# A change to a kernel

A Trainium2 kernel in raw Bass. Each change is traced through the code before it is run; then its result is given, and at the end why.

## The inputs

From the reference program:

~~~python
kernel_name = 'mk_xattn_ffn_d2_seqx_r4_46dfd6'
~~~

The reference program's inputs, by name, type and shape:

~~~text
x: float32 [2, 1024, 256]
ctx_768: float32 [2, 77, 192]
L0_xattn_Wq: float32 [256, 1024]
L0_xattn_Wk: float32 [192, 1024]
L0_xattn_Wv: float32 [192, 1024]
L0_xattn_Wo: float32 [1024, 256]
L0_xattn_bo: float32 [256]
L0_xattn_q_down: float32 [256, 32]
L0_xattn_q_up: float32 [32, 1024]
L0_xattn_q_alpha: float32 [1]
L0_xattn_k_down: float32 [192, 32]
L0_xattn_k_up: float32 [32, 1024]
L0_xattn_k_alpha: float32 [1]
L0_xattn_v_down: float32 [192, 32]
L0_xattn_v_up: float32 [32, 1024]
L0_xattn_v_alpha: float32 [1]
L0_xattn_o_down: float32 [1024, 32]
L0_xattn_o_up: float32 [32, 256]
L0_xattn_o_alpha: float32 [1]
L0_xattn_Wk_ipa: float32 [192, 1024]
L0_xattn_Wv_ipa: float32 [192, 1024]
L0_ffn_Wr1: float32 [256, 64]
L0_ffn_br1: float32 [64]
L0_ffn_Wr2: float32 [64, 8]
L0_ffn_br2: float32 [8]
L0_ffn_Ws1: float32 [256, 1024]
L0_ffn_bs1: float32 [1024]
L0_ffn_Ws2: float32 [1024, 256]
L0_ffn_bs2: float32 [256]
L0_ffn_We1: float32 [8, 256, 1024]
L0_ffn_be1: float32 [8, 1024]
L0_ffn_We2: float32 [8, 1024, 256]
L0_ffn_be2: float32 [8, 256]
L1_xattn_Wq: float32 [256, 256]
L1_xattn_bq: float32 [256]
L1_xattn_Wk: float32 [256, 192]
L1_xattn_bk: float32 [256]
L1_xattn_Wv: float32 [256, 192]
L1_xattn_bv: float32 [256]
L1_xattn_Wo: float32 [256, 256]
L1_xattn_bo: float32 [256]
L1_ffn_router_w: float32 [256, 8]
L1_ffn_w_in: float32 [8, 256, 256]
L1_ffn_b_in: float32 [8, 256]
L1_ffn_w_out: float32 [8, 256, 256]
L1_ffn_b_out: float32 [8, 256]
~~~

## The kernel

This version passes the check below. Parts that the changes do not touch are left out, as marked.

~~~python
# ... lines 1 to 3 stand in the diff
FP = mybir.dt.float32
FR = mybir.dt.float32r
I32 = mybir.dt.int32
ALU = mybir.AluOpType
ACT = mybir.ActivationFunctionType
AX = mybir.AxisListType
P = 128
NB, SEQ, D = 2, 1024, 256
TOK = NB * SEQ
NT = TOK // P
DK = D // P
KEYS, IPA, DC = 77, 4, 192
# ... lines 16 to 21 stand in the diff
LOW = 32
SPLIT = LOW + 1
class Layer:
    def __init__(self, n, heads, dh, segments, lora, hid, shared, func):
        self.n, self.heads, self.dh, self.segments = n, heads, dh, segments
        self.lora, self.hid, self.shared, self.func = lora, hid, shared, func
        self.scale = dh ** -0.5
        self.by_head = len(segments) == 1
        self.hp = P // dh
        self.groups = heads // self.hp
# ... lines 32 to 41 left out
        self.tiles = ROUTED + self.sh_tiles
LAYERS = [
    Layer(0, 16, 64, [(0, KEYS - IPA), (KEYS - IPA, KEYS)], True, 1024, True, ACT.Silu),
    Layer(1, 8, 32, [(0, KEYS)], False, 256, False, ACT.Gelu_apprx_tanh),
]
class Shared:
    pass
def wait(eng, sem, value):
    if not isinstance(value, int) or value > 0:
        eng.wait_ge(sem, value)
# ... lines 52 to 58 left out
class Prepare:
    def __init__(self, nc, g, x, sem):
        self.nc, self.g, self.x = nc, g, x
        self.s_x, self.s_c, self.s_st = sem("prep_x_loaded"), sem("prep_const"), sem("prep_stats")
        self.s_zf = sem("prep_zero_tile")
    def load(self, sp):
# ... lines 65 to 73 stand in the diff
        gp.memset(g.before[:], 1.0).then_inc(self.s_c, 1)
        gp.memset(g.ones[:], 1.0).then_inc(self.s_c, 1)
        pool.wait_ge(self.s_c, 3)
        gp.affine_select(out=g.ident[:], in_=g.ident[:], compare_op=ALU.not_equal, fill=1.0,
                         base=0, pattern=[[-1, P]], channel_multiplier=1).then_inc(self.s_c, 1)
        gp.affine_select(out=g.before[:], in_=g.before[:], compare_op=ALU.is_gt, fill=0.0,
                         base=0, pattern=[[1, P]], channel_multiplier=-1).then_inc(self.s_c, 1)
        gp.iota(g.iota_e[:], pattern=[[0, NT], [1, E]], base=0, channel_multiplier=0,
                allow_small_or_imprecise_dtypes=True).then_inc(self.s_c, 1)
        gp.iota(g.iota_thr[:], pattern=[[0, E], [ST, TOK // ST]], base=0, channel_multiplier=0,
# ... lines 84 to 90 stand in the diff
    def tile_statistics(self, dve, t):
        if t == 0:
            dve.wait_ge(self.s_x, 16)
        self.nc.vector.bn_stats(self.g.stats[:, t, :], self.g.X[:, t, :]).then_inc(self.s_st, 1)
# ... lines 95 to 101 left out
class InverseDeviation:
    def __init__(self, nc, g, sem, tag):
        self.nc, self.g = nc, g
        self.s_v, self.s_q, self.s_r = sem(tag + "_var_eps"), sem(tag + "_sqrt"), sem(tag + "_chain")
# ... lines 106 to 108 left out
    def dve(self, dve):
# ... lines 110 to 114 left out
        v.tensor_tensor(g.sq[:], g.rstd[:], g.rstd[:], ALU.mult).then_inc(s_r, 1)
        dve.wait_ge(s_r, 2)
        v.tensor_tensor(g.sq[:], g.sq[:], g.ve[:], ALU.mult).then_inc(s_r, 1)
        dve.wait_ge(s_r, 3)
        v.tensor_scalar(g.sq[:], g.sq[:], -0.5, 1.5, ALU.mult, ALU.add).then_inc(s_r, 1)
# ... lines 120 to 130 stand in the diff
    s_kv, s_bd = sem(T + "kv"), sem(T + "block_diagonal")
# ... lines 132 to 134 left out
    s_r = sem(T + "rows")
    G, n, hp, dh = L.groups, L.n_g, L.hp, L.dh
    HD = L.heads * dh
    org = KEYS - IPA
    KA = min(DK, 512 // n)
# ... lines 140 to 170 stand in the diff
        ps_u = pb("ps_u", [P, 2, 512])
# ... lines 172 to 174 left out
        base = [sum(L.win[:gi]) for gi in range(G)]
# ... lines 176 to 178 left out
        def first_head(eng):
            keys = L.segments[0][1]
            eng.memset(head0[:, 0:keys], 1.0).then_inc(s_zero, 1)
            eng.memset(head0[:, keys:], 0.0).then_inc(s_zero, 1)
# ... lines 183 to 189 stand in the diff
                    prepare.load(sp)
                if prepare:
                    prepare.zero_slots(sp)
                if before:
                    before.sync(sp)
# ... lines 195 to 201 stand in the diff
                        for k in range(CK):
                            last = nc.tensor.matmul(ps_u[0:RANK, i, 0:NB * KEYS], down[:, k, :], c[:, k], start=k == 0, stop=k == CK - 1)
                        last.then_inc(s_lk, 1)
                def keys_values(gi):
                    wait(pe, s_bd, gi - 1)
# ... lines 207 to 213 stand in the diff
                            parts.append((up[:, gs], low[:, i]))
# ... lines 215 to 224 left out
                for gi in range(G):
                    gs = slice(gi * P, gi * P + P)
                    if L.lora:
                        for r, (up, down) in enumerate(((qu, qd), (od, ou))):
                            wait(pe, s_u_sb, gi * n_u + r - 1)
                            nc.tensor.matmul(ps_u[:, r, 0:D], up[:, gs], down[:], start=True, stop=True).then_inc(s_u, 1)
# ... lines 231 to 237 stand in the diff
                            wait(pe, s_u_sb, gi * n_u + b - 1)
# ... lines 239 to 261 left out
            def _(pool):
                if prepare:
                    prepare.constants(pool)
# ... lines 265 to 280 stand in the diff
                    nc.vector.memset(vbd[:], 0.0).then_inc(s_zero, 1)
                    prepare.ones(dve)
                    dve.wait_ge(s_al, 1)
                    dve.wait_ge(s_lq, 16 * len(loads_lq))
# ... lines 285 to 301 left out
                def add_tile():
                    if added[0] < NT:
                        if before:
                            before.add(dve, added[0])
                        else:
# ... lines 307 to 317 stand in the diff
                            dve.wait_ge(s_u, gi * n_u + r + 1)
                            nc.vector.tensor_tensor(dst[:, gi, :], dst[:, gi, :], ps_u[:, r, 0:D], ALU.add).then_inc(s_u_sb, 1)
                    if gi + 2 < G:
                        block_diagonal(gi + 2)
                    if not L.lora:
                        for b in range(NB):
# ... lines 324 to 327 left out
                            nc.vector.tensor_tensor(g.row[LOW:SPLIT, b, gi * n:(gi + 1) * n], ps_u[0:1, u % 2, 0:n],
                                                    g.row[0:1, b, gi * n:(gi + 1) * n], ALU.subtract).then_inc(s_u_sb, 1)
                    for j, (b, k0) in enumerate(a_items):
                        a = gi * len(a_items) + j
                        dve.wait_ge(s_ahi, a + 1)
# ... lines 333 to 339 stand in the diff
                        deviation.dve(dve)
                for i, (b, ch, nch) in enumerate(b_items):
                    dve.wait_ge(s_bhi, i + 1)
                    nc.vector.tensor_tensor(g.Bl[L.n][:, b, ch:ch + nch, :], ps_b[:, i % 2, 0:nch, :],
# ... lines 344 to 349 stand in the diff
            @block.scalar
            def _(act):
# ... lines 352 to 370 left out
    T = f"at{L.n}_"
    s_xn, s_xt, s_xhi, s_xlo = sem(T + "xn"), sem(T + "x_transposed"), sem(T + "x_high"), sem(T + "x_low")
# ... lines 373 to 375 left out
    s_o, s_res, s_bn, s_pad, s_aggr = sem(T + "out"), sem(T + "residual"), sem(T + "bn"), sem(T + "pad"), sem(T + "aggr")
    H, NS, CH = L.heads, len(L.segments), L.chunks
    with ExitStack() as ctx:
        sb = lambda name, shape, dt=FP: ctx.enter_context(nc.sbuf_tensor(T + name, shape, dt))
        pb = lambda name, shape: ctx.enter_context(nc.psum_tensor(T + name, shape, FP))
        xn = sb("xn", [P, 2, D])
# ... lines 382 to 399 left out
        def steps(eng, body, cuts):
            for lo, hi in cuts:
                if hi - lo < 4:
                    for t in range(lo, hi):
                        body(t, t % 2)
                else:
                    with eng.Fori(lo, hi - 1, 2) as i:
                        body(i, lo % 2)
                        body(i + 1, (lo + 1) % 2)
# ... lines 409 to 551 left out
            def _(pool):
                def step(t, q):
                    wait(pool, s_inv, t + 1)
                    e = pr[:, q, 0:L.cols].rearrange("p (h j) -> p h j", h=H)
                    for i, (j0, j1) in enumerate(L.segments):
                        last = nc.gpsimd.tensor_tensor(e[:, :, j0:j1], e[:, :, j0:j1],
                                                       inv[:, :, i:i + 1].to_broadcast([P, H, j1 - j0]), ALU.mult)
                    last.then_inc(s_pn, 1)
                with pool.Fori(0, NT - 1, 2) as i:
                    step(i, 0)
                    step(i + 1, 1)
def allocate(nc, ctx, sem):
    sb = lambda name, shape, dt=FP: ctx.enter_context(nc.sbuf_tensor(name, shape, dt))
    g = Shared()
    g.X = sb("X", [P, NT, D])
    g.stats, g.mv = sb("stats", [P, NT, 6]), sb("mean_var", [P, NT, 2])
    g.ve, g.sq, g.rstd = sb("var_eps", [P, NT]), sb("deviation", [P, NT]), sb("rstd", [P, NT])
    g.ident, g.before, g.ones = sb("ident", [P, P]), sb("before", [P, P]), sb("ones", [P, P])
# ... lines 570 to 579 stand in the diff
    sb = lambda name, shape: ctx.enter_context(nc.sbuf_tensor(f"{name}{L.n}", shape, FR))
# ... lines 581 to 583 left out
        g.row = sb("row", [P, NB, L.cols])
class Chain:
    def __init__(self, nc, sem, T):
        self.nc, self.sem, self.done = nc, sem(T + "chain"), 0
    def link(self, dve, ins):
        self.done += 1
        ins.then_inc(self.sem, 1)
        dve.wait_ge(self.sem, self.done)
    def prefix(self, dve, bufs, n):
        v, src, to, d = self.nc.vector, bufs[0], 1, 1
# ... lines 594 to 602 left out
    link = lambda ins: chain.link(dve, ins)
# ... lines 604 to 611 left out
        link(v.scalar_tensor_tensor(out=b.tmp[:], in0=b.eq[:], scalar=-float(E), in1=b.far[:], op0=ALU.mult, op1=ALU.add))
# ... lines 613 to 615 left out
    link(v.scalar_tensor_tensor(out=b.pro2[:], in0=b.is1[:], scalar=-4.0, in1=b.pro[:], op0=ALU.mult, op1=ALU.add))
    choose(b.pro2, b.p2, b.i2, b.is2)
class Dense:
    CT = 4
    def __init__(self, nc, ctx, g, L, w, sem):
        self.nc, self.g, self.L, self.w, self.sem = nc, g, L, w, sem
        T = self.T = "d_"
        sb = lambda name, shape, dt=FP: ctx.enter_context(nc.sbuf_tensor(T + name, shape, dt))
# ... lines 624 to 630 left out
        self.ex, self.wt = sb("ex", [P, NT, E]), sb("wt", [P, NT, E])
# ... lines 632 to 635 left out
    def load(self, sp, e):
        q = e % 2
        wait(sp, self.s_w1l, e - 1)
        sp.dma_start(self.w1s[:, q, :], self.w["w1"][e]).then_inc(self.s_w1d[q], 16)
        wait(sp, self.s_w2l, e - 1)
        sp.dma_start(self.w2s[:, q, :], self.w["w2"][e]).then_inc(self.s_w2d[q], 16)
        wait(sp, self.s_h, self.L.m1 * self.NC * (e - 1))
        sp.dma_start(self.b1s[:, q, :], self.w["b1"][e]).then_inc(self.s_b1d[q], 16)
# ... lines 644 to 658 left out
        nc, g, sem, T, CT, NC = self.nc, self.g, self.sem, self.T, self.CT, self.NC
# ... lines 660 to 662 left out
        s_w, s_rh, s_rl = sem(T + "router_loaded"), sem(T + "router_high"), sem(T + "router_low")
        s_xn, s_t = sem(T + "xn"), sem(T + "transposed")
        s_xh, s_xl = sem(T + "x_high"), sem(T + "x_low")
# ... lines 666 to 669 left out
            xn = sb("xn", [P, NT, D])
            rt, rh, rl = sb("router", [P, DK, E]), sb("router_h", [P, DK, E], FR), sb("router_l", [P, DK, E], FR)
# ... lines 672 to 676 left out
                def _(sp):
                    sp.dma_start(rt[:], self.w["r"]).then_inc(s_w, 16)
                    for e in range(2):
                        self.load(sp, e)
                    sp.dma_start(self.b2d[:], self.w["b2d"]).then_inc(self.s_b, 16)
# ... lines 682 to 755 left out
        nc, g, L, sem, T, CT, NC = self.nc, self.g, self.L, self.sem, self.T, self.CT, self.NC
        C, M1 = CT * P, L.m1
        PAIR = 2 * NC
        xh, xl, wt, b2d = self.xh, self.xl, self.wt, self.b2d
        s_m1, s_hh, s_hl, s_m2 = (sem(T + n) for n in ("first", "hidden_high", "hidden_low", "second"))
        s_h = self.s_h
        s_x, s_wt, s_out = (sem(T + n) for n in ("added", "weights", "stored"))
# ... lines 763 to 775 left out
            def steps(eng, body):
                for r in range(PAIR):
                    body(0, r)
                with eng.Fori(1, E // 2 - 1) as i:
                    for r in range(PAIR):
                        body(i, r)
                for r in range(PAIR + 1):
                    body(E // 2 - 1, r)
            with nc.Block() as block:
                @block.sync
                def _(sp):
                    for e in range(2, E):
                        self.load(sp, e)
                    for t in range(NT):
                        sp.wait_ge(s_x, (E - 1) * NT + t + 1)
                        sp.dma_start(out[t * P:(t + 1) * P, :], g.X[:, t, :]).then_inc(s_out, 16)
                    sp.wait_ge(s_out, 16 * NT)
# ... lines 793 to 918 left out
class Route:
    def __init__(self, nc, ctx, g, m, L, w, sem):
        self.nc, self.g, self.m, self.L, self.w, self.sem = nc, g, m, L, w, sem
        T = self.T = f"r{L.n}_"
        sb = lambda name, shape, dt=FP: ctx.enter_context(nc.sbuf_tensor(T + name, shape, dt))
        t8 = lambda name: sb(name, [P, NT, E])
        t1 = lambda name: sb(name, [P, NT, 1])
        self.ex, self.pro, self.pro2, self.eq, self.tmp, self.far = (t8(n) for n in ("ex", "pro", "pro2", "eq", "tmp", "far"))
        self.is1, self.is2, self.both, self.slot = (t8(n) for n in ("is1", "is2", "both", "slot"))
        self.mx, self.sm, self.inv, self.p1, self.p2, self.i1, self.i2, self.ed, self.sf = (
            t1(n) for n in ("mx", "sm", "inv", "p1", "p2", "i1", "i2", "ed", "sf"))
# ... lines 930 to 935 stand in the diff
        self.s_k, self.s_eid = sem(T + "slots"), sem(T + "tile_experts")
    def logits(self):
        nc, g, m, L, w, sem, T = self.nc, self.g, self.m, self.L, self.w, self.sem, self.T
        s_w, s_xn, s_t, s_xt = sem(T + "weights"), sem(T + "xn"), sem(T + "transposed"), [sem(f"{T}x_copied{k}") for k in range(DK)]
        s_r1, s_relu, s_lg = sem(T + "hidden"), sem(T + "relu"), sem(T + "logits")
        deviation = InverseDeviation(nc, g, sem, T + "ln")
        CT, RH = 4, D // 4
        with ExitStack() as ctx:
# ... lines 944 to 953 left out
            with nc.Block() as block:
                @block.sync
# ... lines 956 to 961 stand in the diff
# ... lines 962 to 990 left out
                def _(act):
                    deviation.act(act)
                    nc.scalar.preload_act_table(ACT.Exp)
                    for c in range(chunks + 1):
                        if c < chunks:
                            act.wait_ge(s_t, c + 1)
                            wait(act, s_r1, c - 1)
                            nc.scalar.copy(xt[:, c % 2, 0, :], ps_x[:, c % 2, 0, :]).then_inc(s_xt[0], 1)
                        if c >= 1:
                            act.wait_ge(s_r1, c)
                            wait(act, s_lg, c - 2)
                            nc.scalar.activation(hid[:, 1 - c % 2, :], ps_r[:, 1 - c % 2, :], ACT.Relu, bias=rb1[:, 0:1]).then_inc(s_relu, 1)
                    act.wait_ge(self.chain.sem, 2)
                    nc.scalar.activation(self.ex[:], sh[:], ACT.Exp).then_inc(self.s_ex, 1)
                @block.vector
                def _(dve):
                    v = nc.vector
# ... lines 1008 to 1014 stand in the diff
# ... lines 1015 to 1026 left out
        v, g, link = self.nc.vector, self.g, self.chain.link
# ... lines 1028 to 1037 left out
    def number(self, dve, ps_c):
        v, g, m, c = self.nc.vector, self.g, self.m, self.chain
# ... lines 1040 to 1047 stand in the diff
        link(dve, v.tensor_copy(run[0][:, 1:NT, :], ps_c[:, 1, 0:NT - 1, :]))
# ... lines 1049 to 1053 left out
    def slots(self, dve):
        v, g, m, L, c = self.nc.vector, self.g, self.m, self.L, self.chain
        link, nt_e, start, past, tile_e = c.link, self.nt_e, self.start, self.past, self.tile_e
# ... lines 1057 to 1061 left out
        for i, is_it in enumerate((self.is1, self.is2)):
            link(dve, v.tensor_tensor(self.tmp[:], self.slot[:], is_it[:], ALU.mult))
            link(dve, v.tensor_reduce(self.mx[:], self.tmp[:], AX.X, ALU.add))
            v.tensor_copy(m.slots[:, i, :], self.mx[:, :, 0]).then_inc(self.s_k, 1)
        link(dve, v.tensor_tensor(past[:], ends[0:1, :, :].rearrange("p e a -> p a e").to_broadcast([1, ROUTED, E]),
                                  g.iota_tile[0:1], ALU.is_le))
        link(dve, v.tensor_reduce(tile_e[:], past[:], AX.X, ALU.add))
# ... lines 1069 to 1090 stand in the diff
# ... lines 1091 to 1093 left out
    with ExitStack() as ctx:
        sb = lambda name, shape, dt=FP: ctx.enter_context(nc.sbuf_tensor(T + name, shape, dt))
        pb = lambda name, shape: ctx.enter_context(nc.psum_tensor(T + name, shape, FP))
# ... lines 1097 to 1108 stand in the diff
        ps_c = ps_o[:, 1].rearrange("p a d -> p (a d)")[:, 0:2 * NT * E].rearrange("p (s t e) -> p s t e", s=2, t=NT)
        arrived = lambda j, q: 8 * j + (8 if q else 16)
        first = lambda a, q, k, i: a[:, q, k * L.hid + i * P:k * L.hid + (i + 1) * P]
        second = lambda a, q, i: a[:, q, i * D:(i + 1) * D]
        S = L.sh_tiles
        ROWS = ST // P
        def steps(eng, body, lo, hi, cuts=(3, J - 2)):
            for j in range(lo, cuts[0]):
                body(j, j % 2)
            for c0, c1 in zip(cuts, cuts[1:]):
                if c1 - c0 < 4:
                    for j in range(c0, c1):
                        body(j, j % 2)
                else:
                    with eng.Fori(c0, c1 - 1, 2) as i:
                        body(i, c0 % 2)
                        body(i + 1, 1 - c0 % 2)
            for j in range(cuts[-1], hi):
                body(j, j % 2)
# ... lines 1128 to 1134 left out
            nc.vector.tensor_tensor(w2l[:, q, :], w2s[:, q, :], w2h[:, q, :], ALU.subtract).then_inc(s_w2l, 1)
# ... lines 1136 to 1145 stand in the diff
                    return w[a][bass.ds(e, 1)].rearrange("a p n -> p (a n)")
                def make(shared):
                    def step(j, q):
                        static = isinstance(j, int)
                        if not static or j < J:
# ... lines 1151 to 1166 stand in the diff
# ... lines 1167 to 1170 left out
                make(True)(1, 1)
# ... lines 1172 to 1178 stand in the diff
                    static = isinstance(j, int)
                    if not static or j + 1 < J:
                        wait(pe, s_xl[1 - q], arrived(j + 1, 1 - q))
                        wait(pe, s_xlo, j)
# ... lines 1183 to 1216 left out
            def _(act):
                def make(shared):
                    def step(j, q):
# ... lines 1220 to 1226 left out
                        if not static or 0 <= j < J:
# ... lines 1228 to 1230 left out
                            for mp in range(MP):
# ... lines 1232 to 1237 left out
                                last.then_inc(s_h, 1)
# ... lines 1239 to 1250 stand in the diff
                nc.scalar.preload_act_table(L.func)
                steps(act, make(True), 0, 3, (3,))
# ... lines 1253 to 1260 stand in the diff
                    def step(j, q):
                        static = isinstance(j, int)
# ... lines 1263 to 1268 stand in the diff
                                wait(dve, s_hh, j * MP + mp + 1)
                                nc.vector.tensor_tensor(hl[:, q, MG * mp:MG * (mp + 1), :], hf[:, MG * mp:MG * (mp + 1), :],
                                                        hh[:, q, MG * mp:MG * (mp + 1), :], ALU.subtract).then_inc(s_hl, 1)
                        if not static or 1 <= j <= J:
# ... lines 1273 to 1276 left out
# ... lines 1277 to 1283 stand in the diff
# ... lines 1284 to 1286 left out
                                nc.vector.tensor_tensor(x, x, yo[:, 1 - q], ALU.add).then_inc(s_sx, 1)
# ... lines 1288 to 1291 left out
                        if not static or j + 1 < J:
                            wait(dve, s_m2, j)
                            wait(dve, s_w2d[1 - q], arrived(j + 1, 1 - q))
                            nc.vector.tensor_copy(w2h[:, 1 - q, :], w2s[:, 1 - q, :]).then_inc(s_w2h, 1)
# ... lines 1296 to 1349 stand in the diff
    with ExitStack() as ctx:
        handles = []
        def sem(name):
            handles.append(nc.alloc_semaphore(name=name))
            return handles[-1]
# ... lines 1355 to 1376 stand in the diff
                    dense.prepare()
# ... lines 1378 to 1384 left out
    rows = lambda a, p: c(a.reshape(a.shape[0] // p, p, a.shape[1]).transpose(1, 0, 2))
# ... lines 1386 to 1400 left out
    def experts(p, w1, b1, w2, b2):
        n, _, hid = w1.shape
        out[p + "w1"] = c(w1.reshape(n, DK, P, hid).transpose(0, 2, 1, 3).reshape(n, P, -1))
        out[p + "b1"] = c(b1.reshape(n, hid // P, P).transpose(0, 2, 1))
        out[p + "w2"] = c(w2.reshape(n, hid // P, P, D).transpose(0, 2, 1, 3).reshape(n, P, -1))
        out[p + "b2"] = c(b2)
# ... lines 1407 to 1413 left out
    for row in range(P):
# ... lines 1415 to 1433 left out
~~~

## The check

Each version is built for the chip and then run in the instruction-level simulator with its race detector on. The run must end, and the outputs must be finite and agree with the reference within bounds. A version can fail by a data race, a semaphore race, a deadlock, NaN or inf, wrong values, a read of memory that it has not written, or a refusal by the build. The simulator fills memory that was never written with NaN and refuses most reads of bytes that still belong to an earlier tile.

## Change 1, to the kernel above

~~~diff
--- before.py
+++ after.py
@@ -1,3 +1,4 @@
+import math
 from contextlib import ExitStack
 import concourse.bass as bass
 from concourse import mybir
@@ -16,6 +17,7 @@
 CP, CK = 96, 2
 RANK = 32
 E, TOPK = 8, 2
+TOKEN, GATE, ROW = D, D + 1, D + 2
 ST = 256
 ROUTED = (TOK * TOPK + E * (ST - 1)) // ST
 EPS = 1e-5
@@ -65,9 +67,9 @@
         sp.dma_start(self.g.X[:], self.x.rearrange("(t p) d -> p t d", p=P)).then_inc(self.s_x, 16)
     def zero_slots(self, sp):
         rows = self.g.xs.rearrange("(a p) d -> p a d", p=P)
-        sp.wait_ge(self.s_zf, 1)
+        sp.wait_ge(self.s_zf, 3)
         for a in range(0, rows.shape[1], 2):
-            sp.dma_start(rows[:, a:a + 2, :], self.g.zero[:].rearrange("p (a d) -> p a d", a=2)).then_inc(self.g.s_zeroed, 16)
+            sp.dma_start(rows[:, a:a + 2, :], self.g.zero[:]).then_inc(self.g.s_zeroed, 16)
     def constants(self, pool):
         g, gp = self.g, self.nc.gpsimd
         gp.memset(g.ident[:], 0.0).then_inc(self.s_c, 1)
@@ -84,7 +86,10 @@
                 allow_small_or_imprecise_dtypes=True).then_inc(self.s_c, 1)
         gp.iota(g.iota_tile[:], pattern=[[1, ROUTED], [0, E]], base=0, channel_multiplier=0,
                 allow_small_or_imprecise_dtypes=True).then_inc(self.s_c, 1)
-        gp.memset(g.zero[:], 0.0).then_inc(self.s_zf, 1)
+        gp.memset(g.zero[:, :, 0:D], 0.0).then_inc(self.s_zf, 1)
+        gp.memset(g.zero[:, :, GATE:ROW], 0.0).then_inc(self.s_zf, 1)
+        gp.iota(g.zero[:, :, TOKEN:GATE], pattern=[[0, 2], [1, 1]], base=TOK, channel_multiplier=1,
+                allow_small_or_imprecise_dtypes=True).then_inc(self.s_zf, 1)
     def ones(self, dve):
         dve.wait_ge(self.s_c, 8)
         self.nc.vector.tensor_copy(self.g.ones_r[:], self.g.ones[:]).then_inc(self.s_st, 1)
@@ -120,11 +125,10 @@
         dve.wait_ge(s_r, 4)
         v.tensor_tensor(g.rstd[:], g.rstd[:], g.sq[:], ALU.mult).then_inc(s_r, 1)
         dve.wait_ge(s_r, 5)
-def attention_setup(nc, g, L, w, sem, prepare, before):
+def attention_setup(nc, g, L, w, sem, prepare, before, early):
     T = f"as{L.n}_"
-    s_wq, s_lq = sem(T + "wq_wo_loaded"), sem(T + "low_rank_loaded")
+    s_lq = sem(T + "low_rank_loaded")
     deviation = InverseDeviation(nc, g, sem, T + "ln")
-    s_w, s_wk, s_wv = sem(T + "context_loaded"), sem(T + "wk_loaded"), sem(T + "wv_loaded")
     s_mask = sem(T + "context_masked")
     s_zero, s_al = sem(T + "zeroed"), sem(T + "alpha")
     s_lk, s_lk_sb = sem(T + "ctx_lora"), sem(T + "ctx_lora_copied")
@@ -140,31 +144,31 @@
     with ExitStack() as ctx:
         sb = lambda name, shape, dt=FP: ctx.enter_context(nc.sbuf_tensor(T + name, shape, dt))
         pb = lambda name, shape: ctx.enter_context(nc.psum_tensor(T + name, shape, FP))
-        c = sb("ctx", [CP, CK, NB, KEYS])
-        wk, wv = sb("wk", [CP, CK, HD]), sb("wv", [CP, CK, HD])
-        wq, wo = sb("wq", [P, G, D]), sb("wo", [P, G, D])
-        bo, head0 = sb("bo", [1, D]), sb("head0", [1, P])
-        loads, loads_k, loads_v = [(c, w["ctx"])], [(wk, w["wk"])], [(wv, w["wv"])]
-        loads_q, loads_lq = [(wq, w["wq"]), (wo, w["wo"]), (bo, w["bo"])], []
-        if L.lora:
+        if early:
+            c, wk, wv, wq, wo, bo, bq, bk, bv = (early.tiles[n] for n in ("ctx", "wk", "wv", "wq", "wo", "bo", "bq", "bk", "bv"))
+            s_w, s_wk, s_wv, s_wq = early.s_w, early.s_wk, early.s_wv, early.s_wq
+            n_w, n_wk, n_wv, n_wq = 1, 2, 2, 4
+        else:
+            c = sb("ctx", [CP, CK, NB, KEYS])
+            wk, wv = sb("wk", [CP, CK, HD]), sb("wv", [CP, CK, HD])
+            wq, wo = sb("wq", [P, G, D]), sb("wo", [P, G, D])
+            bo = sb("bo", [1, D])
+            s_w, s_wk, s_wv, s_wq = (sem(T + n) for n in ("context_loaded", "wk_loaded", "wv_loaded", "wq_wo_loaded"))
             ci = sb("ctx_ipa", [CP, CK, NB, KEYS])
-            loads.append((ci, w["ctx"]))
             wki, wvi = sb("wki", [CP, CK, HD]), sb("wvi", [CP, CK, HD])
             kd, vd = sb("kd", [CP, CK, RANK]), sb("vd", [CP, CK, RANK])
             ku, vu = sb("ku", [RANK, HD]), sb("vu", [RANK, HD])
             qu, qd = sb("qu", [RANK, HD]), sb("qd", [RANK, D])
             od, ou = sb("od", [RANK, HD]), sb("ou", [RANK, D])
             al = sb("al", [RANK, 4])
-            loads = [(kd, w["kd"]), (vd, w["vd"]), (al, w["alphas"].to_broadcast([RANK, 4]))] + loads
-            loads_k += [(ku, w["ku"]), (wki, w["wki"])]
-            loads_v += [(vu, w["vu"]), (wvi, w["wvi"])]
+            loads = [(kd, w["kd"]), (vd, w["vd"]), (al, w["alphas"].to_broadcast([RANK, 4])), (c, w["ctx"]), (ci, w["ctx"])]
+            loads_k = [(wk, w["wk"]), (ku, w["ku"]), (wki, w["wki"])]
+            loads_v = [(wv, w["wv"]), (vu, w["vu"]), (wvi, w["wvi"])]
+            loads_q = [(wq, w["wq"]), (wo, w["wo"]), (bo, w["bo"])]
             loads_lq = [(qu, w["qu"]), (qd, w["qd"]), (od, w["od"]), (ou, w["ou"])]
             low = sb("low", [RANK, 2, NB, KEYS])
-        else:
-            bq, bk, bv = sb("bq", [P, G]), sb("bk", [P, G]), sb("bv", [P, G])
-            loads_k.append((bk, w["bk"]))
-            loads_v.append((bv, w["bv"]))
-            loads_q += [(bq, w["bq"])]
+            n_w, n_wk, n_wv, n_wq = len(loads), len(loads_k), len(loads_v), len(loads_q)
+        head0 = sb("head0", [1, P])
         kbd = sb("kbd", [P, G, NB, n])
         vbd = sb("vbd", [P, NB, sum(L.win)])
         ps_kv = pb("ps_kv", [P, 2, 2, 256])
@@ -183,7 +187,8 @@
         with nc.Block() as block:
             @block.sync
             def _(sp):
-                for group, loaded in ((loads, s_w), (loads_k, s_wk), (loads_v, s_wv), (loads_lq, s_lq), (loads_q, s_wq)):
+                groups = () if early else ((loads, s_w), (loads_k, s_wk), (loads_v, s_wv), (loads_lq, s_lq), (loads_q, s_wq))
+                for group, loaded in groups:
                     for dst, src in group:
                         sp.dma_start(dst[:], src).then_inc(loaded, 16)
                 if prepare:
@@ -195,7 +200,7 @@
             n_u = 2
             @block.tensor
             def _(pe):
-                pe.wait_ge(s_w, 16 * len(loads))
+                pe.wait_ge(s_w, 16 * n_w)
                 if L.lora:
                     pe.wait_ge(s_mask, 2)
                     for i, down in enumerate((kd, vd)):
@@ -207,7 +212,7 @@
                     for i, (main, ipa, up) in enumerate(((wk, wki, ku), (wv, wvi, vu)) if L.lora else ((wk, 0, 0), (wv, 0, 0))):
                         gs = slice(gi * P, gi * P + P)
                         if gi == 0:
-                            pe.wait_ge((s_wk, s_wv)[i], 16 * len((loads_k, loads_v)[i]))
+                            pe.wait_ge((s_wk, s_wv)[i], 16 * (n_wk, n_wv)[i])
                         parts = [(main[:, k, gs], c[:, k]) for k in range(CK)]
                         if L.lora:
                             parts += [(ipa[:, k, gs], ci[:, k]) for k in range(CK)]
@@ -231,7 +236,7 @@
                     if gi + 2 < G:
                         keys_values(gi + 2)
                     if gi == 0:
-                        pe.wait_ge(s_wq, 16 * len(loads_q))
+                        pe.wait_ge(s_wq, 16 * n_wq)
                     pe.wait_ge(s_bd, gi + 1)
                     if not L.lora:
                         for b in range(NB):
@@ -265,16 +270,16 @@
                 if L.lora:
                     nc.gpsimd.memset(kbd[:], 0.0).then_inc(s_zero, 1)
                     first_head(nc.gpsimd)
-                if before:
-                    before.gather(pool)
+                if early:
+                    for zeros in (vbd[:], g.row[:].bitcast(FP)):
+                        nc.gpsimd.memset(zeros, 0.0).then_inc(s_zero, 1)
             @block.vector
             def _(dve):
                 if not L.lora:
                     first_head(nc.vector)
-                    for zeros in (kbd[:], vbd[:], g.row[:].bitcast(FP)):
-                        nc.vector.memset(zeros, 0.0).then_inc(s_zero, 1)
+                    nc.vector.memset(kbd[:], 0.0).then_inc(s_zero, 1)
                 if L.lora:
-                    dve.wait_ge(s_w, 16 * len(loads))
+                    dve.wait_ge(s_w, 16 * n_w)
                     nc.vector.memset(c[:, :, :, org:], 0.0).then_inc(s_mask, 1)
                     nc.vector.memset(ci[:, :, :, 0:org], 0.0).then_inc(s_mask, 1)
                     nc.vector.tensor_scalar(al[:], al[:], 1.0 / RANK, None, ALU.mult).then_inc(s_al, 1)
@@ -307,11 +312,11 @@
                             prepare.tile_statistics(dve, added[0])
                         added[0] += 1
                 if not L.lora:
-                    dve.wait_ge(s_wk, 16 * len(loads_k))
-                    dve.wait_ge(s_wv, 16 * len(loads_v))
+                    dve.wait_ge(s_wk, 16 * n_wk)
+                    dve.wait_ge(s_wv, 16 * n_wv)
                 block_diagonal(0)
                 block_diagonal(1)
-                dve.wait_ge(s_wq, 16 * len(loads_q))
+                dve.wait_ge(s_wq, 16 * n_wq)
                 for gi in range(G):
                     if L.lora:
                         for r, dst in enumerate((wq, wo)):
@@ -333,7 +338,7 @@
                         at = (slice(None), b, slice(k0, k0 + KA), slice(gi * n, (gi + 1) * n))
                         nc.vector.tensor_tensor(g.Al[L.n][at], half_a(a), g.Ah[L.n][at], ALU.subtract).then_inc(s_alo, 1)
                         for _ in range(KA):
-                            if before or gi > 0:
+                            if gi > 0:
                                 add_tile()
                     if prepare and gi == G - 2:
                         prepare.statistics(dve)
@@ -344,6 +349,8 @@
                                             g.Bh[L.n][:, b, ch:ch + nch, :], ALU.subtract).then_inc(s_blo, 1)
                     for _ in range(nch):
                         add_tile()
+                while added[0] < NT:
+                    add_tile()
                 if before:
                     before.statistics(dve)
                     deviation.dve(dve)
@@ -570,10 +577,10 @@
     g.ones_r = sb("ones_r", [P, P], FR)
     g.iota_e, g.iota_thr = sb("iota_e", [P, NT, E]), sb("iota_thr", [P, E, TOK // ST])
     g.s_zeroed = sem("slots_zeroed")
-    g.zero = sb("zero", [P, 2 * D])
+    g.zero = sb("zero", [P, 2, ROW])
     g.iota_tile = sb("iota_tile", [P, ROUTED, E])
-    g.xs = nc.dram_tensor("slots_in", [ROUTED * ST, D], FP, kind="Internal").ap()
-    g.ys = nc.dram_tensor("slots_out", [ROUTED * ST, D], FP, kind="Internal").ap()
+    g.xs = nc.dram_tensor("slots_in", [ROUTED * ST, ROW], FP, kind="Internal").ap()
+    g.acc = nc.dram_tensor("accumulated", [TOK + P, D], FP, kind="Internal").ap()
     g.Ah, g.Al, g.Bh, g.Bl = {}, {}, {}, {}
     return g
 def attention_operands(nc, ctx, g, L):
@@ -930,6 +937,7 @@
         self.n_e, self.nt_e, self.ends_a, self.ends_b = (sb(n, [P, E, 1]) for n in ("n_e", "nt_e", "ends_a", "ends_b"))
         self.start, self.over = sb("start", [P, 1, E]), sb("over", [P, E, TOK // ST])
         self.past, self.tile_e = sb("past", [1, ROUTED, E]), sb("tile_e", [1, ROUTED, 1])
+        self.gates = sb("gates", [P, TOPK, NT])
         self.chain = Chain(nc, sem, T)
         self.s_ex, self.s_cnt, self.s_ct = sem(T + "exp"), sem(T + "choices"), sem(T + "counted")
         self.s_sf, self.s_ed, self.s_num = sem(T + "gate_difference"), sem(T + "gate_exp"), sem(T + "numbered")
@@ -956,6 +964,10 @@
                 def _(sp):
                     for dst, src in loads:
                         sp.dma_start(dst[:], src).then_inc(s_w, 16)
+                @block.gpsimd
+                def _(pool):
+                    nc.gpsimd.iota(m.xn[:, :, TOKEN:GATE], pattern=[[P, NT], [1, 1]], base=0, channel_multiplier=1,
+                                   allow_small_or_imprecise_dtypes=True)
                 @block.tensor
                 def _(pe):
                     def transpose(c):
@@ -1008,7 +1020,7 @@
                     deviation.dve(dve)
                     def normalise(c):
                         for t in range(c * CT, (c + 1) * CT):
-                            v.tensor_scalar(m.xn[:, t, :], g.X[:, t, :], g.mv[:, t, 0:1], g.rstd[:, t:t + 1],
+                            v.tensor_scalar(m.xn[:, t, 0:D], g.X[:, t, :], g.mv[:, t, 0:1], g.rstd[:, t:t + 1],
                                             ALU.subtract, ALU.mult).then_inc(s_xn, 1)
                     normalise(0)
                     normalise(1)
@@ -1040,8 +1052,9 @@
         link = c.link
         dve.wait_ge(self.s_ed, 1)
         link(dve, v.tensor_scalar(self.sf[:], self.ed[:], 1.0, None, ALU.add))
-        link(dve, v.reciprocal(m.wt[:, 0, :], self.sf[:, :, 0]))
-        link(dve, v.tensor_tensor(m.wt[:, 1, :], m.wt[:, 0, :], self.ed[:, :, 0], ALU.mult))
+        link(dve, v.reciprocal(self.gates[:, 0, :], self.sf[:, :, 0]))
+        link(dve, v.tensor_tensor(self.gates[:, 1, :], self.gates[:, 0, :], self.ed[:, :, 0], ALU.mult))
+        link(dve, v.tensor_copy(m.xn[:, :, GATE], self.gates[:, 0, :]))
         dve.wait_ge(self.s_ct, 1)
         run = (self.pro2, self.eq, self.tmp)
         link(dve, v.memset(run[0][:, 0, :], 0.0))
@@ -1069,22 +1082,29 @@
         link(dve, v.tensor_scalar(tile_e[:], tile_e[:], float(E - 1), None, ALU.min))
         v.tensor_copy(m.eid[:, L.sh_tiles:L.tiles], tile_e[:, :, 0]).then_inc(self.s_eid, 1)
         dve.wait_ge(self.s_eid, 1)
-def scatter(nc, g, m, pool):
+def scatter(nc, g, m, router, pool, s_gate):
     pool.wait_ge(g.s_zeroed, 16 * ROUTED * ST // P // 2)
-    for t in range(NT):
-        for i in range(TOPK):
+    for i in range(TOPK):
+        pool.wait_ge(router.s_k, i + 1)
+        if i:
+            pool.wait_ge(m.s_sc, 16 * NT * i)
+            nc.gpsimd.tensor_copy(m.xn[:, :, GATE], router.gates[:, i, :]).then_inc(s_gate, 1)
+            pool.wait_ge(s_gate, i)
+        for t in range(NT):
             nc.gpsimd.indirect_dma_start(
                 out=g.xs, out_offset=bass.IndirectOffsetOnAxis(ap=m.slots[:, i, t:t + 1], axis=0),
                 in_=m.xn[:, t, :], in_offset=None).then_inc(m.s_sc, 16)
-def experts(nc, g, m, L, w, sem, router, idle):
+def experts(nc, g, m, L, w, sem, router, idle, early):
     T = f"e{L.n}_"
     s_w1d, s_w2d, s_xl = ([sem(f"{T}{n}_loaded{q}") for q in range(2)] for n in ("w1", "w2", "x"))
     s_b1, s_b2 = sem(T + "b1_loaded"), sem(T + "b2_loaded")
-    s_st = [sem(f"{T}stored{q}") for q in range(2)]
+    s_st = m.s_st = [sem(f"{T}stored{q}") for q in range(2)]
     s_w1h, s_w1l, s_w2h, s_w2l = sem(T + "w1_high"), sem(T + "w1_low"), sem(T + "w2_high"), sem(T + "w2_low")
     s_tr, s_xh, s_xlo = sem(T + "x_transposed"), sem(T + "x_high"), sem(T + "x_low")
     s_m1, s_h, s_hh, s_hl = sem(T + "first"), sem(T + "hidden"), sem(T + "hidden_high"), sem(T + "hidden_low")
     s_m2, s_ev, s_sx = sem(T + "second"), sem(T + "evacuated"), sem(T + "shared_added")
+    s_acc, s_ys, s_gate = sem(T + "shared_stored"), sem(T + "scaled"), sem(T + "second_gates")
+    yo, token, gate = m.yo, m.token, m.gate
     M1, J = L.m1, L.tiles
     MG = 2 if M1 > 2 else 1
     MP = M1 // MG
@@ -1097,12 +1117,11 @@
         w1s, w2s = sb("w1s", [P, 2, W1]), sb("w2s", [P, 2, W1])
         w1h, w1l = sb("w1h", [P, 2, W1], FR), sb("w1l", [P, 2, W1], FR)
         w2h, w2l = sb("w2h", [P, 2, W1], FR), sb("w2l", [P, 2, W1], FR)
-        xin = sb("xin", [P, 2, ST // P, D])
+        xin = sb("xin", [P, 2, ST // P, ROW])
         xh, xl = sb("xh", [P, 2, DK, ST], FR), sb("xl", [P, 2, DK, ST], FR)
         hf = sb("hf", [P, M1, ST])
         hh, hl = sb("hh", [P, 2, M1, ST], FR), sb("hl", [P, 2, M1, ST], FR)
         b1s, b2s = sb("b1s", [P, NE, M1]), sb("b2s", [P, NE, D])
-        yo = sb("yo", [P, 2, ST // P, D])
         ps_x = pb("ps_x", [P, 2, DK, ST])
         ps_h = pb("ps_h", [P, 4, 2, ST])
         ps_o = pb("ps_o", [P, 2, ST // P, D])
@@ -1136,10 +1155,20 @@
         with nc.Block() as block:
             @block.gpsimd
             def _(pool):
-                pool.wait_ge(router.s_k, TOPK)
-                scatter(nc, g, m, pool)
+                scatter(nc, g, m, router, pool, s_gate)
                 for h in idle:
                     pool.sem_clear(h)
+                pool.wait_ge(s_acc, 16 * S)
+                for n in range(ROUTED):
+                    pool.wait_ge(s_ys, n + 1)
+                    for a in range(ROWS):
+                        before = n * ROWS + a - 1
+                        if before >= 0:
+                            q = before // ROWS % 2
+                            pool.wait_ge(s_st[q], 16 * (before // ROWS // 2 * ROWS + before % ROWS + 1))
+                        nc.gpsimd.indirect_dma_start(
+                            out=g.acc, out_offset=bass.IndirectOffsetOnAxis(ap=token[:, n, a:a + 1], axis=0),
+                            in_=yo[:, n % 2, a, :], in_offset=None, compute_op=ALU.add).then_inc(s_st[n % 2], 16)
             @block.sync
             def _(sp):
                 def of(a, e):
@@ -1151,16 +1180,16 @@
                             e = expert(sp, j)
                             wait(sp, s_w1l, j - 1)
                             sp.dma_start(w1s[:, q, :], of("w1", e)).then_inc(s_w1d[q], 16)
-                            wait(sp, s_tr, j - 1)
+                            wait(sp, s_xlo, j - 1)
                             if shared:
                                 t = j * ROWS
-                                rows = m.xn[:, t:t + ROWS, :] if static else m.xn[:, bass.ds(t, ROWS), :]
+                                rows = m.xn[:, t:t + ROWS, 0:D] if static else m.xn[:, bass.ds(t, ROWS), 0:D]
                             else:
                                 if static and j == S:
                                     sp.wait_ge(m.s_sc, 16 * NT * TOPK)
                                 rows = g.xs.rearrange("(j a p) d -> j p a d", p=P, a=ROWS)
                                 rows = rows[j - S] if static else rows[bass.ds(j - S, 1)].rearrange("j p a d -> p (j a) d")
-                            sp.dma_start(xin[:, q], rows).then_inc(s_xl[q], 16)
+                            sp.dma_start(xin[:, q, :, 0:D] if shared else xin[:, q], rows).then_inc(s_xl[q], 16)
                         if not static or 1 <= j <= J:
                             e = expert(sp, j - 1)
                             wait(sp, s_w2l, j - 2)
@@ -1172,7 +1201,9 @@
                 sp.dma_start(b2s[:], w["b2"].rearrange("(a e) d -> a e d", a=1).to_broadcast([P, NE, D])).then_inc(s_b2, 16)
                 steps(sp, make(True), 2, S, (3, S - 1))
                 sp.wait_ge(router.s_eid, 1)
-                steps(sp, make(False), S, J + 1, (S + 1, J - 2))
+                make(False)(S, S % 2)
+                early.load(sp)
+                steps(sp, make(False), S + 1, J + 1, (S + 1, J - 2))
             @block.tensor
             def _(pe):
                 def step(j, q):
@@ -1239,12 +1270,22 @@
                                 wait(act, s_h, j * MP + mp + 1)
                                 wait(act, s_m2, j - 1)
                                 nc.scalar.copy(hh[:, q, MG * mp:MG * (mp + 1), :], hf[:, MG * mp:MG * (mp + 1), :]).then_inc(s_hh, 1)
-                        if not shared and (not static or j - 2 >= S):
+                        if shared and not static or static and 0 <= j - 2 < S:
+                            wait(act, s_sx, j - 1)
+                            rows = g.acc[0:TOK].rearrange("(j a p) d -> j p a d", p=P, a=ROWS)
+                            t = (j - 2) * ROWS
+                            if static:
+                                act.dma_start(rows[j - 2], g.X[:, t:t + ROWS, :]).then_inc(s_acc, 16)
+                            else:
+                                act.dma_start(rows[bass.ds(j - 2, 1)].rearrange("j p a d -> p (j a) d"),
+                                              g.X[:, bass.ds(t, ROWS), :]).then_inc(s_acc, 16)
+                        elif not static or j - 2 >= S:
                             wait(act, s_ev, j - 1)
-                            rows = g.ys.rearrange("(j a p) d -> j p a d", p=P, a=ROWS)
                             n = j - 2 - S
-                            rows = rows[n] if static else rows[bass.ds(n, 1)].rearrange("j p a d -> p (j a) d")
-                            act.dma_start(rows, yo[:, q]).then_inc(s_st[q], 16)
+                            for a in range(ROWS):
+                                last = nc.scalar.activation(yo[:, q, a, :], yo[:, q, a, :], ACT.Copy,
+                                                            scale=gate[:, n, a:a + 1] if static else gate[:, bass.ds(n, 1), a:a + 1])
+                            last.then_inc(s_ys, 1)
                     return step
                 make(True)(-1, 1)
                 router.gate(act)
@@ -1253,8 +1294,6 @@
                 act.wait_ge(router.s_eid, 1)
                 steps(act, make(True), 3, S + 1, (3, S + 1))
                 steps(act, make(False), S + 1, J + 2, (S + 3, J - 2))
-                for n in (ROUTED - 2, ROUTED - 1):
-                    act.wait_ge(s_st[n % 2], arrived(n, n % 2))
             @block.vector
             def _(dve):
                 def make(shared):
@@ -1263,6 +1302,11 @@
                         if not static or j + 1 < J:
                             low_w1(dve, j + 1, 1 - q)
                             wait(dve, s_xh, j + 2)
+                            if not shared or static and j + 1 >= S:
+                                n = j + 1 - S
+                                for dst, col in ((token, TOKEN), (gate, GATE)):
+                                    nc.vector.tensor_copy(dst[:, n, :] if static else dst[:, bass.ds(n, 1), :].rearrange("p n a -> p (n a)"),
+                                                          xin[:, 1 - q, :, col])
                             nc.vector.tensor_tensor(xl[:, 1 - q], ps_x[:, 1 - q], xh[:, 1 - q], ALU.subtract).then_inc(s_xlo, 1)
                         if not static or 0 <= j < J:
                             for mp in range(MP):
@@ -1277,7 +1321,7 @@
                             n = j - 3 - S
                             if not static or n >= 0:
                                 if not shared:
-                                    wait(dve, s_st[1 - q], arrived(n, 1 - q))
+                                    wait(dve, s_st[1 - q], ROWS * arrived(n, 1 - q))
                             nc.vector.tensor_tensor(yo[:, 1 - q], ps_o[:, 1 - q], b2s[:, bass.ds(e, 1), :].to_broadcast([P, ST // P, D]),
                                                     ALU.add).then_inc(s_ev, 1)
                             if shared:
@@ -1296,54 +1340,64 @@
                             low_w2(dve, j + 1, 1 - q)
                     return step
                 router.choose(dve)
-                steps(dve, make(True), -1, S + 1, (3, S + 1))
+                steps(dve, make(True), -1, S + 1, (3, S - 1))
                 steps(dve, make(False), S + 1, J + 1, (S + 3, J - 2))
-class Combine:
-    NBUF = 4
-    def __init__(self, nc, ctx, g, m, L, sem, out):
-        self.nc, self.g, self.m, self.L, self.out = nc, g, m, L, out
-        T = f"c{L.n}_"
-        self.s_g = [sem(f"{T}gathered{q}") for q in range(self.NBUF)]
-        self.s_f, self.s_x, self.s_bn, self.s_out = sem(T + "used"), sem(T + "x"), sem(T + "bn"), sem(T + "stored")
-        self.y = ctx.enter_context(nc.sbuf_tensor(T + "y", [P, self.NBUF, TOPK, D], FP))
-    def gather(self, pool):
-        for t in range(NT):
-            wait(pool, self.s_f, t + 1 - self.NBUF)
-            for i in range(TOPK):
-                self.nc.gpsimd.indirect_dma_start(
-                    out=self.y[:, t % self.NBUF, i, :], out_offset=None, in_=self.g.ys,
-                    in_offset=bass.IndirectOffsetOnAxis(ap=self.m.slots[:, i, t:t + 1], axis=0)).then_inc(self.s_g[t % self.NBUF], 16)
+class Reload:
+    PARTS = 4
+    def __init__(self, nc, g, m, L, sem):
+        self.nc, self.g, self.m = nc, g, m
+        T = f"l{L.n}_"
+        self.s_x = [sem(f"{T}x_loaded{i}") for i in range(self.PARTS)]
+        self.s_bn = sem(T + "bn")
     def sync(self, sp):
-        if self.out is not None:
-            for t in range(NT):
-                sp.wait_ge(self.s_f, t + 1)
-                sp.dma_start(self.out[t * P:(t + 1) * P, :], self.g.X[:, t, :]).then_inc(self.s_out, 16)
-            sp.wait_ge(self.s_out, 16 * NT)
+        for n in (ROUTED - 2, ROUTED - 1):
+            sp.wait_ge(self.m.s_st[n % 2], 16 * ST // P * (n // 2 + 1))
+        rows = self.g.acc[0:TOK].rearrange("(t p) d -> p t d", p=P)
+        each = NT // self.PARTS
+        for i, s in enumerate(self.s_x):
+            ts = slice(i * each, (i + 1) * each)
+            sp.dma_start(self.g.X[:, ts, :], rows[:, ts, :]).then_inc(s, 16)
     def add(self, dve, t):
-        v, q = self.nc.vector, t % self.NBUF
-        dve.wait_ge(self.s_g[q], 16 * TOPK * (t // self.NBUF + 1))
-        x = self.g.X[:, t, :]
-        for i in range(TOPK):
-            done, n = (self.s_f, t + 1) if i == TOPK - 1 else (self.s_x, t + 1)
-            v.scalar_tensor_tensor(out=x, in0=self.y[:, q, i, :], scalar=self.m.wt[:, i, t:t + 1],
-                                   in1=x, op0=ALU.mult, op1=ALU.add).then_inc(done, 1)
-            dve.wait_ge(done, n)
-        if self.out is None:
-            v.bn_stats(self.g.stats[:, t, :], x).then_inc(self.s_bn, 1)
+        each = NT // self.PARTS
+        if t % each == 0:
+            dve.wait_ge(self.s_x[t // each], 16)
+        self.nc.vector.bn_stats(self.g.stats[:, t, :], self.g.X[:, t, :]).then_inc(self.s_bn, 1)
     def statistics(self, dve):
         dve.wait_ge(self.s_bn, NT)
         for t in range(NT):
             last = self.nc.vector.bn_aggr(self.g.mv[:, t, :], self.g.stats[:, t, :])
         last.then_inc(self.s_bn, 1)
         dve.wait_ge(self.s_bn, NT + 1)
-def mixture(nc, g, m, L, w, sem, handles):
+class Early:
+    def __init__(self, space, w):
+        HD = LAYERS[1].heads * LAYERS[1].dh
+        G = LAYERS[1].groups
+        shapes = {"ctx": [CP, CK, NB, KEYS], "wk": [CP, CK, HD], "wv": [CP, CK, HD], "wq": [P, G, D], "wo": [P, G, D],
+                  "bo": [1, D], "bq": [P, G], "bk": [P, G], "bv": [P, G]}
+        self.w, self.tiles, at = w, {}, 0
+        for name, shape in shapes.items():
+            n = math.prod(shape[1:])
+            flat = space[0:shape[0], at:at + n]
+            dims = [f"d{i}" for i in range(len(shape) - 1)]
+            sizes = {d: size for d, size in zip(dims[1:], shape[2:])}
+            self.tiles[name] = flat.rearrange(f"p ({' '.join(dims)}) -> p {' '.join(dims)}", **sizes)
+            at += n
+    def semaphores(self, sem):
+        self.s_w, self.s_wk, self.s_wv, self.s_wq = (sem("early_" + n) for n in ("ctx", "wk", "wv", "wq_wo"))
+    def load(self, sp):
+        for names, loaded in ((("ctx",), self.s_w), (("wk", "bk"), self.s_wk), (("wv", "bv"), self.s_wv),
+                              (("wq", "wo", "bo", "bq"), self.s_wq)):
+            for name in names:
+                sp.dma_start(self.tiles[name][:], self.w[name]).then_inc(loaded, 16)
+def mixture(nc, g, m, L, w, sem, handles, early):
     with ExitStack() as ctx:
-        m.xn = ctx.enter_context(nc.sbuf_tensor(f"m{L.n}_xn", [P, NT, D], FP))
+        m.xn = m.space[:].rearrange("p (t d) -> p t d", t=NT)
         idle = [h for h in handles if h is not g.s_zeroed]
+        early.semaphores(sem)
         router = Route(nc, ctx, g, m, L, w, sem)
         router.logits()
         m.s_sc = sem(f"m{L.n}_scattered")
-        experts(nc, g, m, L, w, sem, router, idle)
+        experts(nc, g, m, L, w, sem, router, idle, early)
         for h in idle:
             nc.release_semaphore(h)
 def build(nc, t, out):
@@ -1355,22 +1409,24 @@
         g = allocate(nc, ctx, sem)
         ms = []
         for L in LAYERS:
-            sb = lambda name, shape, dt=FP: ctx.enter_context(nc.sbuf_tensor(f"m{L.n}_{name}", shape, dt))
-            m = Shared()
-            m.wt, m.slots = sb("weights", [P, TOPK, NT]), sb("slots", [P, TOPK, NT], I32)
-            m.eid = sb("tile_expert", [1, L.tiles + 1], I32)
-            ms.append(m)
+            ms.append(Shared())
         part = lambda p: {k[len(p):]: a for k, a in t.items() if k.startswith(p)}
+        weights = lambda L: {**part(f"a{L.n}_"), "ctx": t["ctx"]}
         for L, m in zip(LAYERS, ms):
             with ExitStack() as attn:
                 attention_operands(nc, attn, g, L)
-                with ExitStack() as extra:
-                    prepare = Prepare(nc, g, t["x"], sem) if L.n == 0 else None
-                    before = Combine(nc, extra, g, ms[L.n - 1], LAYERS[L.n - 1], sem, None) if L.n else None
-                    attention_setup(nc, g, L, {**part(f"a{L.n}_"), "ctx": t["ctx"]}, sem, prepare, before)
+                prepare = Prepare(nc, g, t["x"], sem) if L.n == 0 else None
+                before = Reload(nc, g, ms[L.n - 1], L, sem) if L.n else None
+                attention_setup(nc, g, L, weights(L), sem, prepare, before, early if L.n else None)
                 attention(nc, g, L, sem)
             if L.shared:
-                mixture(nc, g, m, L, part(f"m{L.n}_"), sem, handles)
+                sb = lambda name, shape, dt=FP: ctx.enter_context(nc.sbuf_tensor(f"m{L.n}_{name}", shape, dt))
+                m.slots, m.eid = sb("slots", [P, TOPK, NT], I32), sb("tile_expert", [1, L.tiles + 1], I32)
+                m.token, m.gate = sb("token", [P, ROUTED, ST // P], I32), sb("gate", [P, ROUTED, ST // P])
+                m.space = sb("xn", [P, NT * ROW])
+                m.yo = sb("yo", [P, 2, ST // P, D])
+                early = Early(m.space, weights(LAYERS[1]))
+                mixture(nc, g, m, L, part(f"m{L.n}_"), sem, handles, early)
             else:
                 with ExitStack() as last:
                     dense = Dense(nc, last, g, L, part(f"m{L.n}_"), sem)
~~~

### Trace

1. The hunks in order.
 - `TOKEN, GATE, ROW = 256, 257, 258`.
 - `zero_slots` and `constants`: `g.zero` becomes [P,2,258], and `s_zf` counts 3.
 - `attention_setup`: `early` supplies layer 1's tiles and semaphores. Zeroing of `vbd` and `g.row` moves to GpSimd. `add_tile` is skipped at gi 0, with a closing `while`.
 - `allocate`: `g.xs` rows widen to 258, `g.ys` goes, and `g.acc` [TOK+P, D] arrives.
 - Route: `gates`, an iota into `m.xn`'s token column, and a gate column copy.
 - `scatter`: two passes, with a gate rewrite between them.
 - `experts`: accumulating DMAs on Pool, X stored by ACT, gate scaling on ACT, token/gate copies on DVE, changed cuts, and `early.load`.
 - `Combine` becomes `Reload`; `Early` is added; `build` moves allocations.

2. Zero rows. Three GpSimd writes to disjoint columns each raise `s_zf`, and SP waits for 3. The iota `[[0, 2], [1, 1]], base=TOK, channel_multiplier=1` gives TOK+p. Slot rows are `(a p)`, so a padding slot on partition p names row 2048+p. Highest index is 2175; `g.acc` has 2176 rows. In bounds.

3. Are indices unique within one accumulating DMA? The Trainium skill's DMA page keeps one addend for a repeated index. 128 slots of one expert hold distinct tokens, and padding rows differ by p. Unique.

4. Scatter, i=0: `s_k` ≥ 1, then 16 DMAs. i=1: `s_k` ≥ 2 and `s_sc` ≥ 256, which only the first 16 can supply. The gate copy follows, then `s_gate` ≥ 1. SP's shared loads read only columns 0:D, so the gate rewrite overlaps nothing they read. The token iota carries no increment; its order before scatter rests on the end of the earlier Block, whose implementation is not printed.

5. SP at j=8: `wait(sp, s_xlo, 7)` covers tiles 0..6, and `s_sc` ≥ 512 covers every scatter read. Then `early.load` writes `m.space`. Does it overwrite tile 7's source, whose load is not awaited? Early takes 308+4·512+256+6 = 2618 elements. Tile 7 starts at 14·258 = 3612. Disjoint; tile 5 (from 2580) is covered by `s_xlo`. Closed.

6. DVE cuts (3, S-1) = (3,7): loop j=3..6, then static 7 and 8. At 7, n=0; at 8, n=1. `make(False)` starts at 9 with n=2 and reaches j+1=30, n=22. All 23 token/gate columns are written. They read `xin` after `s_xh` ≥ j+2. `xin` reuse now waits on `s_xlo`, whose increment follows both copies on the same FIFO engine.

7. ACT: the X store for tile 0 is at j=2, tiles 1..6 at j=3..8, tile 7 at static j=9, making 8 increments of 16. Pool waits `16 * S` = 128. `wait(act, s_sx, j - 1)` matches tile j-2. The row map (j a p) agrees with X's (t p). Scaling begins at j=10 with n=0, after `s_ev`, and by then DVE has written that gate.

8. Pool serialisation: n=0,a=1 waits s_st[0] ≥ 16; n=1,a=0 waits s_st[0] ≥ 32; n=1,a=1 waits s_st[1] ≥ 16; n=2,a=0 waits s_st[1] ≥ 32; n=2,a=1 waits s_st[0] ≥ 48. Each names exactly its predecessor, with one DMA in flight. That meets the skill's warning on accumulates beside other accesses. DVE reuse of `yo` waits 2·arrived(n): for n=0, 32. n=1 with q-slot 1 gives 2·16 = 32. Correct. `Reload.sync` waits s_st[1] ≥ 352 (11 odd tiles) and s_st[0] ≥ 384 (12 even tiles). These match the totals.

9. Who writes `g.acc` before each accumulate reads it? The name first exists in this diff, so every use is visible. Its plain writer is ACT's store through `g.acc[0:TOK]`, covering rows 0..2047. No store, memset or zeroing DMA touches rows 2048..2175. The tensor is `kind="Internal"`, so nothing is supplied from outside either.

10. Are those rows reached? There are 23·256 = 5888 slots, of which 4096 are routed; 1792 are padding. Each padding slot carries TOK+p in its token column, and Pool issues `compute_op=ALU.add` at that row. An accumulate reads its destination first. That read finds unwritten DRAM, filled with NaN. NaN plus (bias result × gate 0) is NaN, written back. The zero gate does not help: the NaN is in the destination. Every schedule meets this.

11. Does it reach an output? `Reload` reads only `g.acc[0:TOK]`, so rows 2048 and up never return to X. The NaN is confined to scratch. The harm depends on whether the check inspects a DMA's accumulated value; it names NaN "on the way".

12. Layer 1 setup. Early tiles are written under `s_w`, `s_wk`, `s_wv`, `s_wq` with 1, 2, 2, 4 loads, matching n_w..n_wq. `s_zero` still gets five increments. X is reloaded in four parts, each with its own semaphore; `add` waits at t = 0, 4, 8, 12. The `while` loop finishes 16 tiles before `statistics`.

13. Space in mixture, bytes per partition. Expert weights 98304, assuming W1 = 2048 and NE = 9; xin 4128; xh/xl 8192; hf 8192; hh/hl 32768; b1s/b2s 9504; yo 4096; X 16384; space 16512. Subtotal 198080. Statistics and constants add about 6320, and Route with m's small tiles about 7700, giving roughly 212100 of about 212,800. Growth is 672 against about 480 freed, including layer 1's m. Tight but about 200 net; unseen lines keep it from being settled.

14. Operands: ACT Copy with a [P,1] fp32 scale is an accepted pointer form. The dynamic form is [P,1,1], whose acceptance by the builder is not printed. The accumulate is issued from GpSimd, as the skill requires.

15. Ranking. The certain event is the accumulate into rows 2048..2175 of `g.acc`, never initialised, yielding NaN during the mixture. Space and the dynamic scale are only possible faults. The orderings all close. The forecast is a failure by NaN on the way, with real doubt because no output reads those rows.

Verdict before the run: it produces NaN or inf (chance of passing: 47 in 100).

### Result

The version passed the check. It also gave the right result on a Trainium2 chip.

## Why change 1 passed

A near version failed with a data race:

~~~text
RaceCondition: Single-core race (core 0)
READ(accumulated) without proper synchronization with prior op WRITE(accumulated) that updates e0_stored1 to 16, but this READ only waited on e0_stored1 >= 0. Both are SDMA packets (numbered per (queue, engine) ring, over the whole run, in the order their producers registered them): prior is packet #34 on SWDGE queue 0 (qPoolDynamic) engine 9; current is packet #35 on SWDGE queue 0 (qPoolDynamic) engine 9: same ring (engine 9), but no packet from #34 up to (not including) #35 carries DMB, and a bit on the later packet itself orders nothing before it. Remedy: DMB on the earlier packet (or one b [cut]
[cut]
~~~

From that version to this one:

~~~diff
--- before.py
+++ after.py
@@ -1162,7 +1162,9 @@
                 for n in range(ROUTED):
                     pool.wait_ge(s_ys, n + 1)
-                    if n:
-                        pool.wait_ge(s_st[1 - n % 2], ROWS * arrived(n - 1, 1 - n % 2))
                     for a in range(ROWS):
+                        before = n * ROWS + a - 1
+                        if before >= 0:
+                            q = before // ROWS % 2
+                            pool.wait_ge(s_st[q], 16 * (before // ROWS // 2 * ROWS + before % ROWS + 1))
                         nc.gpsimd.indirect_dma_start(
                             out=g.acc, out_offset=bass.IndirectOffsetOnAxis(ap=token[:, n, a:a + 1], axis=0),
@@ -1414,8 +1416,7 @@
             with ExitStack() as attn:
                 attention_operands(nc, attn, g, L)
-                if True:
-                    prepare = Prepare(nc, g, t["x"], sem) if L.n == 0 else None
-                    before = Reload(nc, g, ms[L.n - 1], L, sem) if L.n else None
-                    attention_setup(nc, g, L, weights(L), sem, prepare, before, early if L.n else None)
+                prepare = Prepare(nc, g, t["x"], sem) if L.n == 0 else None
+                before = Reload(nc, g, ms[L.n - 1], L, sem) if L.n else None
+                attention_setup(nc, g, L, weights(L), sem, prepare, before, early if L.n else None)
                 attention(nc, g, L, sem)
             if L.shared:
~~~

The weakest place is the run of accumulating DMAs into `g.acc`. Each reads its destination rows and writes them later. The skill's DMA page says nothing holds the bytes in between, and that one queue or engine does not order a DMA's read after an earlier DMA's write; only the earlier one's completion semaphore does.

The line that closes it is `pool.wait_ge(s_st[q], 16 * (before // ROWS // 2 * ROWS + before % ROWS + 1))`, placed inside the `a` loop. For n=1, a=1 it gives `before` = 2, q = 1 and a wait for 16. For n=2, a=0 it gives q = 1 and 32.

The near version waited once per tile, before the `a` loop, on the other slot's semaphore. Its a=1 DMA had no wait on its own tile's a=0 DMA. The message shows this: the prior write brings `e0_stored1` to 16, while the read waited only for 0. The pair is likely n=1, a=0 and a=1.

A routed tile serves one expert, so real tokens differ between its halves. Padding slots in both halves name row TOK+p, so those rows can collide. The lost update would likely stay in scratch rows (near version on the chip: not run).

The padding rows start unwritten, but `rows = self.g.acc[0:TOK]...` never loads them, so whatever they hold reaches no output.

The trace in hindsight. Step 15 went wrong. Step 10 says "Every schedule meets this", and step 15 turned that into a failure. It assumed that a NaN, if the unwritten rows hold one, trips the check inside a DMA accumulate. Step 11 had already found the answer: "`Reload` reads only `g.acc[0:TOK]`, so rows 2048 and up never return to X." Step 11 is wrong, however, where it says that the check names NaN "on the way": the printed check asks for finite outputs and lists "NaN or inf" without those words. The code gives `g.acc` `TOK + P` rows, of which the last P are a dump for padding, and the zero gate is not needed to protect the output. The pass shows that this access is tolerated; it does not show what those rows contained.

Step 8's semaphore numbers recount correctly and close the real risk. It stopped short of naming the bytes that the a=0 and a=1 DMAs can share, the padding rows. The "possible" faults of step 15 are absent: the passing version fits, and its dynamic `scale` operand builds. Step 13's 672 and 480 bytes and step 5's 2618 elements also recount correctly.

To carry over. When indirect accumulating DMAs replace a gather, check that each one waits for the full completion of the previous DMA that can touch the same rows, including two halves of one tile that share padding rows. For a dump region like the last P rows of `g.acc`, follow whether any later load reads it before calling its contents a fault.
